# A change to a kernel

A Trainium2 kernel in raw Bass. Each change is traced through the code before it is run; then its result is given, and at the end why.

## The inputs

From the reference program:

~~~python
kernel_name = 'mk_prb_d1_jaxref_r2_24aaca'
_drawn_inputs = setup_inputs
def setup_inputs(seed: int=0):
    np.random.seed(seed)
    _w = jnp.asarray
    def _L0_attn_setup():
        import jax, jax.numpy as jnp
        import numpy as np
        EMB = 512
        HEADS = 16
        HEAD_DIM = EMB // HEADS
        key = jax.random.key(seed)
        ks = jax.random.split(key, 5)
        B, N = (2, 1024)
        x = jax.random.normal(ks[0], (B, N, EMB), dtype=jnp.float32)
        lim_qkv = 1.0 / np.sqrt(EMB)
        qkv_w = jax.random.uniform(ks[1], (3 * EMB, EMB), minval=-lim_qkv, maxval=lim_qkv, dtype=jnp.float32)
        qkv_b = jax.random.uniform(ks[2], (3 * EMB,), minval=-lim_qkv, maxval=lim_qkv, dtype=jnp.float32)
        proj_w = jax.random.uniform(ks[3], (EMB, EMB), minval=-lim_qkv, maxval=lim_qkv, dtype=jnp.float32)
        proj_b = jax.random.uniform(ks[4], (EMB,), minval=-lim_qkv, maxval=lim_qkv, dtype=jnp.float32)
        return {'x': x, 'qkv_w': qkv_w, 'qkv_b': qkv_b, 'proj_w': proj_w, 'proj_b': proj_b}
    _L0_attn_in = _L0_attn_setup()
    def _L0_ffn_setup():
        import jax, jax.numpy as jnp
        import numpy as np
        TOP_K = 2
        key = jax.random.key(seed)
        ks = jax.random.split(key, 6)
        B, S, D, E = (8, 2048, 512, 8)
        s = 1.0 / np.sqrt(D)
        return {'x': jax.random.normal(ks[0], (B, S, D), dtype=jnp.float32), 'Wr': jax.random.normal(ks[1], (D, E), dtype=jnp.float32) * s, 'br': jnp.zeros((E,), dtype=jnp.float32), 'W1': jax.random.normal(ks[2], (E, D, D), dtype=jnp.float32) * s, 'b1': jnp.zeros((E, D), dtype=jnp.float32), 'W2': jax.random.normal(ks[3], (E, D, D), dtype=jnp.float32) * s, 'b2': jnp.zeros((E, D), dtype=jnp.float32)}
    _L0_ffn_in = _L0_ffn_setup()
    _d = {'L0_attn_x': _L0_attn_in['x'], 'L0_attn_qkv_w': _L0_attn_in['qkv_w'], 'L0_attn_qkv_b': _L0_attn_in['qkv_b'], 'L0_attn_proj_w': _L0_attn_in['proj_w'], 'L0_attn_proj_b': _L0_attn_in['proj_b'], 'L0_ffn_Wr': _L0_ffn_in['Wr'], 'L0_ffn_br': _L0_ffn_in['br'], 'L0_ffn_W1': _L0_ffn_in['W1'], 'L0_ffn_b1': _L0_ffn_in['b1'], 'L0_ffn_W2': _L0_ffn_in['W2'], 'L0_ffn_b2': _L0_ffn_in['b2']}
    _x0 = _d['L0_attn_x']
    _d['L0_attn_x'] = jax.random.normal(jax.random.fold_in(jax.random.key(seed), 1), (4, 2048, 512), dtype=_x0.dtype)
    del _x0
    return _d
def setup_inputs(seed=0):
    import zlib
    import numpy as np
    out = dict(_drawn_inputs(seed))
    spreads = {'L0_ffn_br': (0.0, 0.1), 'L0_ffn_b1': (0.0, 0.1), 'L0_ffn_b2': (0.0, 0.1)}
    factors = {'L0_attn_qkv_w': 3.531, 'L0_attn_qkv_b': 4.175, 'L0_attn_proj_b': 3.037}
    for name, (base, spread) in spreads.items():
        noise = np.random.default_rng([zlib.crc32(name.encode()), seed]).standard_normal(out[name].shape)
        drawn = base * np.exp(spread * noise) if base else spread * noise
        out[name] = jnp.asarray(drawn.astype(out[name].dtype))
    for name, factor in factors.items():
        out[name] = (out[name] * factor).astype(out[name].dtype)
    return out
~~~

## The kernel

This version passes the check below. Parts that the changes do not touch are left out, as marked.

~~~python
import concourse.bass as bass
from concourse import mybir
from collections import namedtuple
from contextlib import ExitStack
F32 = mybir.dt.float32
F32R = mybir.dt.float32r
U32 = mybir.dt.uint32
ALU = mybir.AluOpType
ACT = mybir.ActivationFunctionType
AX = mybir.AxisListType
P = 128
B, N, C = 4, 2048, 512
H, D = 16, 32
E = 8
EPS = 1e-5
SCALE = float(D) ** -0.5
CC = C // P
TOK = 512
NCH = N // TOK
TT = TOK // P
HQ = H // 4
NQ = B * HQ
KT = N // P
def since(base, count):
    return max(base + count, 0) if isinstance(base, int) else base + count
Front = namedtuple("Front", "at space ident ident_ok ones unit_max row_max shift head_ld q_ld unit_ready bank_read max_done rows_ready "
                            "shift_done shift_ld ones_ok")
def next_place(nc):
    return -(-nc.sbuf_base // 32) * 32
def front_keys(front):
    return front.space[0:3 * D + 1, 0:4 * N].rearrange("p (h n) -> p h n", n=N)
def front_queries(front, qc):
    at = 4 * N + qc * 4 * TOK
    return front.space[0:3 * D + 1, at:at + 4 * TOK].rearrange("p (h n) -> p h n", n=TOK)
def dense_stage(nc, front, x, x0, wqkvT, qk_bT, v_b, wr, br, w1, b1T, w2, b2, proj_b, qh_d, ql_d, kh_d, kl_d, v_d, y_d):
    NW = 3 * C
    WP = 2 * C
    ORDER = ["qk"] * 8 + ["v"] * 4 + ["h", "h", "t"] * 4
    PER = {k: ORDER.count(k) for k in ("qk", "v", "h", "t")}
    ctx = ExitStack()
    with ctx:
        def sb(name, shape, dt):
            return ctx.enter_context(nc.sbuf_tensor(name, shape, dt))
        def sem(name):
            return ctx.enter_context(nc.semaphore(name))
        wq_flat = [front.space[:, i * CC * NW:(i + 1) * CC * NW] for i in range(2)]
        wq_hi, wq_lo = (w.rearrange("p (c n) -> p c n", n=NW) for w in wq_flat)
# ... lines 48 to 54 stand in the diff
        h_hi = sb("h_hi", [P, 2, TOK], F32R)
        h_lo = sb("h_lo", [P, 2, TOK], F32R)
        qk_hi = sb("qk_hi", [P, 2, TOK], F32R)
        qk_lo = sb("qk_lo", [P, 2, TOK], F32R)
        v_out = sb("v_out", [P, 2, C], F32)
        y_out = sb("y_out", [P, 2, C], F32)
        x_res = sb("x_res", [P, 2, C], F32)
        v_bias = sb("v_bias", [P, C], F32)
        p_bias = sb("p_bias", [P, C], F32)
        y_bias = sb("y_bias", [P, C], F32)
        qk_bias = sb("qk_bias", [P, 8], F32)
        b1_sb = sb("b1_sb", [P, 2, CC], F32)
        ident, ident_ok = front.ident, front.ident_ok
# ... lines 68 to 77 left out
        br_sb = sb("br_sb", [B, E], F32)
        score = sb("score", [B, E], F32)
        top = sb("top", [B, E], F32)
        top_i = sb("top_i", [B, E], U32)
# ... lines 82 to 87 stand in the diff
        stage_ld = [sem(f"stage_ld{i}") for i in range(2)]
        flat_ld = [sem(f"flat_ld{i}") for i in range(3)]
        w_hi_done, w_lo_done = sem("w_hi_done"), sem("w_lo_done")
        x_ld = [sem(f"x_ld{i}") for i in range(TT)]
        ln_step, var_summed, var_ready, rstd_done, ln_done = sem("ln_step"), sem("var_summed"), sem("var_ready"), sem("rstd_done"), sem("ln_done")
        ready = {k: sem(f"{k}_ready") for k in ("qk", "v", "h", "t")}
        t_hi, t_lo = sem("t_hi"), sem("t_lo")
        qk_hi_done, qk_lo_done = sem("qk_hi_done"), sem("qk_lo_done")
        v_done, gelu_done, h_hi_done, h_lo_done, h_used = (
            sem(n) for n in ("v_done", "gelu_done", "h_hi_done", "h_lo_done", "h_used"))
        emptied = {"qk": qk_lo_done, "v": v_done, "h": gelu_done, "t": t_lo}
        o_ready, y_added, y_done = sem("o_ready"), sem("y_added"), sem("y_done")
        qk_st = [sem(f"qk_st{i}") for i in range(2)]
        v_st = [sem(f"v_st{i}") for i in range(2)]
        y_st = [sem(f"y_st{i}") for i in range(2)]
        res_ld = [sem(f"res_ld{i}") for i in range(2)]
        b1_ld, bias_half, bias_done = sem("b1_ld"), sem("bias_half"), sem("bias_done")
        NPRE = CC * NW // WP
        NEXP = 2 * 2 * CC * C // WP
# ... lines 107 to 129 left out
                return o_ready, b * NCH * TT + i * TT
            return h_used, since(b * NCH * 7, i * 7 + max(j - 1, 0))
        def bank_of_t(n):
            return n if n < TT else (8 + 4 + 3 * (n % TT) + 2) % 4
# ... lines 134 to 144 stand in the diff
                sp.dma_start(x0_sb, x0).then_inc(x0_ld, 16)
                for t in range(TT):
                    sp.dma_start(xt[:, t, :], x[t * P:(t + 1) * P, :]).then_inc(x_ld[t], 16)
                sp.dma_start(wr_sb[:, :, :], wr.rearrange("(c p) e -> p c e", p=P)).then_inc(const_ld, 16)
# ... lines 149 to 159 left out
                for t in range(TT):
                    sp.wait_ge(ready["t"], t + 1)
                    sp.dma_start(xt[:, t, :], x[TOK + t * P:TOK + (t + 1) * P, :]).then_inc(x_ld[t], 16)
# ... lines 163 to 165 left out
                def load_piece(b, pick, m):
                    e, mat, c2 = m // 4, m // 2 % 2, m % 2
                    sp.wait_ge(w_lo_done, b * NEXP + NPRE + m - 1)
                    src = (w1, w2)[mat][bass.ds(pick[e], 1), c2 * 2 * P:(c2 + 1) * 2 * P, :]
                    sp.dma_start(stage[:, m % 2, :].rearrange("p (c n) -> p c n", n=C),
# ... lines 171 to 176 stand in the diff
                        sp.wait_ge(qk_st[i], B * NCH * 4 * 32)
                    for qc in range(2):
# ... lines 179 to 185 stand in the diff
                def turn(b, last):
                    def load_first_bias(pick):
                        sp.wait_ge(gelu_done, b * NCH * PER["h"])
                        for e in range(2):
                            sp.dma_start(b1_sb[:, e, :], b1T[bass.ds(pick[e], 1), :, :].rearrange("a p c -> (a p) c")).then_inc(b1_ld, 16)
                    def load_second_bias(pick):
                        sp.wait_ge(y_added, b * NCH * TT)
                        for e in range(2):
# ... lines 194 to 199 stand in the diff
                            sp.wait_ge(qk_lo_done, b * NCH * 8 + i * 8 + m + 1)
                            sp.dma_start(hi_d[bass.ds(b * HQ + m % 4, 1), :, dst].rearrange("a p n -> (a p) n"),
                                         qk_hi[:, m % 2, :].bitcast(F32)).then_inc(qk_st[m % 2], 16)
                            sp.dma_start(lo_d[bass.ds(b * HQ + m % 4, 1), :, dst].rearrange("a p n -> (a p) n"),
                                         qk_lo[:, m % 2, :].bitcast(F32)).then_inc(qk_st[m % 2], 16)
# ... lines 205 to 211 left out
                        for t in range(TT):
                            sp.wait_ge(v_done, b * NCH * TT + i * TT + t + 1)
# ... lines 214 to 223 left out
                        if not (last and i >= NCH - 2):
                            for t in range(TT):
                                sp.wait_ge(ready["t"], b * NCH * TT + i * TT + TT + t + 1)
                                sp.dma_start(xt[:, t, :], x[bass.ds(tok + 2 * TOK + t * P, P), :]).then_inc(x_ld[t], 16)
# ... lines 228 to 236 left out
                        for t in range(TT):
                            if i == 0 and t < 2:
                                sp.wait_ge(bias_half, b + 1)
                            else:
                                sp.wait_ge(y_added, b * NCH * TT + i * TT + t - 1)
# ... lines 242 to 251 left out
                sp.dma_start(front_queries(front, 0)[3 * D:3 * D + 1, :, :].bitcast(F32), front.shift[:, :].bitcast(F32)).then_inc(front.shift_ld, 16)
                for i in range(2):
                    sp.wait_ge(qk_st[i], B * NCH * 4 * 32)
# ... lines 255 to 257 left out
            def _(pool):
                pool.memset(ident[:, :], 0.0).then_inc(zeroed, 1)
                pool.wait_ge(zeroed, 1)
                pool.affine_select(out=ident[:, :], in_=ident[:, :], compare_op=ALU.not_equal, fill=1.0, base=0,
                                   pattern=[[-1, P]], channel_multiplier=1).then_inc(ident_ok, 1)
                def inverse_deviation(rows, cols, count):
                    pool.wait_ge(var_ready, count)
                    pool.tensor_tensor(rstd[0:rows, 0:cols], var_eps[0:rows, 0:cols], minus_half[0:rows, 0:cols],
# ... lines 266 to 271 left out
                def turn(b, last):
                    for i in range(NCH):
                        if not (last and i == NCH - 1):
                            inverse_deviation(P, TT, b * NCH + i + 3)
                        for j in range(8):
# ... lines 277 to 281 left out
                            if last and i == NCH - 1 and 2 <= j < 6:
                                pool.wait_ge(ready["v"], B * NCH * TT)
                                pool.wait_ge(h_lo_done, b * NCH * 8 + n + 1)
                                pool.memset(front_keys(front)[3 * D:3 * D + 1, j - 2, :].bitcast(F32), 1.0).then_inc(front.ones_ok, 1)
                                pool.wait_ge(front.ones_ok, j)
                        for t in range(TT):
# ... lines 288 to 290 left out
                            pool.wait_ge(y_added, b * NCH * TT + n + 1)
# ... lines 292 to 295 left out
            def _(act):
                def transposed_hi(b, n, s, t):
                    act.wait_ge(ready["t"], b * NCH * TT + n + 1)
                    act.activation(xnT_hi[:, s, :, t * P:(t + 1) * P],
                                   rot[bank_of_t(n)][:, :].rearrange("p (c n) -> p c n", n=P), ACT.Copy).then_inc(t_hi, 1)
                def expert(b, m):
                    act.wait_ge(stage_ld[m % 2], 16 * (2 if m % 2 else 1) + 16 * (NEXP // 2 * b + m // 2 + 1))
                    if not is_first(b):
                        if m < 2:
                            act.wait_ge(ready["h"], b * NCH * 8 - 4)
                        elif m < 4:
                            act.wait_ge(h_used, b * NCH * 7 - 3)
                        elif m < 6:
                            act.wait_ge(ready["h"], b * NCH * 8)
# ... lines 310 to 313 left out
                for k in range(NPRE):
# ... lines 315 to 318 left out
                    act.activation(wq_hi[:, :, k * PW:(k + 1) * PW], pre_place[k], ACT.Copy).then_inc(w_hi_done, 1)
                def turn(b, last):
                    for i in range(NCH):
                        for m in range(8):
                            n = i * 8 + m
                            act.wait_ge(ready["qk"], b * NCH * 8 + n + 1)
                            if n == 0:
                                act.wait_ge(const_ld, 80)
                            act.wait_ge(qk_st[m % 2], since(b * NCH * 4 * 32, (n // 2) * 32))
                            act.activation(qk_hi[:, m % 2, :], rot[m % 4][:, :], ACT.Identity,
# ... lines 329 to 333 left out
                        for j in range(8):
# ... lines 335 to 337 left out
                            act.wait_ge(ready["h"], b * NCH * 8 + n + 1)
                            act.wait_ge(h_lo_done, since(b * NCH * 8, n - 1))
                            act.activation(h_f[:, j % 2, :], rot[bank_of_h(j, last and i == NCH - 1)][:, :], ACT.Gelu,
                                           bias=b1_sb[:, j // 4, j % 4:j % 4 + 1]).then_inc(gelu_done, 1)
# ... lines 342 to 351 left out
                act.wait_ge(front.rows_ready, 1)
                act.activation(front.shift[:, :], rot[0][0:4 * TT, 0:P], ACT.Copy, scale=-1.0).then_inc(front.shift_done, 1)
            @block.vector
            def _(dve):
                dve.wait_ge(x0_ld, 16)
                def combine(rows, cols, stepped, count):
                    r, c = slice(0, rows), slice(0, cols)
# ... lines 359 to 363 left out
                    dve.scalar_tensor_tensor(out=mean_gap[r, c], in0=mean_gap[r, c], scalar=C / 4.0, in1=mean_gap[r, c],
# ... lines 365 to 369 left out
                    dve.tensor_scalar(var_eps[r, c], var_eps[r, c], 1.0 / C, EPS, ALU.mult, ALU.add).then_inc(var_ready, 1)
# ... lines 371 to 384 left out
                def transposed_lo(b, n, s, t):
                    dve.wait_ge(t_hi, b * NCH * TT + n + 1)
                    dst = slice(t * P, (t + 1) * P)
                    dve.tensor_tensor(xnT_lo[:, s, :, dst], rot[bank_of_t(n)][:, :].rearrange("p (c n) -> p c n", n=P),
                                      xnT_hi[:, s, :, dst].bitcast(F32), ALU.subtract).then_inc(t_lo, 1)
# ... lines 390 to 396 stand in the diff
                                             scalar=0.5 if m // 2 % 2 else 1.0,
                                             in1=we_flat[0][:, m * WP:(m + 1) * WP].bitcast(F32),
                                             op0=ALU.mult, op1=ALU.subtract).then_inc(w_lo_done, 1)
# ... lines 400 to 407 left out
                dve.tensor_copy(x0T[:, :, :], rot[0][:, 0:CC * B].rearrange("p (c b) -> p c b", b=B)).then_inc(x0_sbd, 1)
                for t in range(TT):
                    norm_apply(0, 0, t)
                for k in range(NPRE):
# ... lines 412 to 415 left out
                    dve.tensor_tensor(wq_lo[:, :, k * PW:(k + 1) * PW], pre_place[k],
                                      wq_hi[:, :, k * PW:(k + 1) * PW].bitcast(F32), ALU.subtract).then_inc(w_lo_done, 1)
                    if k == 2:
                        dve.wait_ge(x0_sc, 1)
                        dve.wait_ge(const_ld, 80)
                        dve.tensor_tensor(score[:, :], acc[0][0:B, 0:E], br_sb[:, :], ALU.add).then_inc(x0_step, 1)
# ... lines 422 to 433 left out
                def turn(b, last):
                    for i in range(NCH):
                        for m in range(8):
                            n = i * 8 + m
                            dve.wait_ge(qk_hi_done, b * NCH * 8 + n + 1)
                            dve.wait_ge(qk_st[m % 2], since(b * NCH * 4 * 32, (n // 2) * 32))
                            dve.scalar_tensor_tensor(out=qk_lo[:, m % 2, :], in0=rot[m % 4][:, :], scalar=qk_bias[:, m:m + 1],
                                                     in1=qk_hi[:, m % 2, :].bitcast(F32), op0=ALU.add,
                                                     op1=ALU.subtract).then_inc(qk_lo_done, 1)
                            if i == 0 and is_first(b) and m in FIRST_M:
# ... lines 444 to 449 stand in the diff
                                elif m == 5:
                                    norm_combine(b, i + 1)
                                elif m >= 6:
                                    norm_apply(b, i + 1, 2 * (m - 6))
                                    norm_apply(b, i + 1, 2 * (m - 6) + 1)
                        for t in range(TT):
                            n = i * TT + t
# ... lines 457 to 462 stand in the diff
                            if end:
                                units(first_unit(j), UNITS[j][0])
                            dve.wait_ge(gelu_done, b * NCH * 8 + n + 1)
                            dve.wait_ge(*used_hidden(b, i, j))
# ... lines 467 to 472 stand in the diff
                                expert_lo(b, FIRST_J[j])
                            if i == 0 and not is_first(b) and j in LATE_J:
                                expert_lo(b, LATE_J[j])
# ... lines 476 to 479 left out
                        for t in range(TT):
                            n = i * TT + t
                            dve.wait_ge(o_ready, b * NCH * TT + n + 1)
                            dve.wait_ge(res_ld[t % 2], b * (NCH * TT // 2 + 1) * 16 + (n // 2 + 2) * 16)
# ... lines 484 to 495 stand in the diff
            def _(pe):
                pe.wait_ge(ident_ok, 1)
                pe.wait_ge(x0_norm, 1)
                for c in range(CC):
                    last_op = pe.transpose(rot[0][:, c * B:(c + 1) * B], x0_sb[:, c * P:(c + 1) * P], ident[0:B, 0:B])
                last_op.then_inc(x0_tr, 1)
                pe.wait_ge(x0_sbd, 1)
                def transpose_tile(b, n, t):
                    pe.wait_ge(ln_done, b * NCH * TT + n + 1)
                    for c in range(CC):
                        op = pe.transpose(rot[bank_of_t(n)][:, c * P:(c + 1) * P], xt[:, t, c * P:(c + 1) * P], ident[:, :])
                    op.then_inc(ready["t"], 1)
                def split_product(out, pairs, start, stop):
                    for k, ((lh, ll), (rh, rl)) in enumerate(pairs):
                        pe.matmul(out, lh, rh, start=start and k == 0, stop=False)
                        pe.matmul(out, lh, rl, start=False, stop=False)
                        op = pe.matmul(out, ll, rh, start=False, stop=stop and k == len(pairs) - 1)
                    return op
                for t in range(TT):
                    transpose_tile(0, t, t)
                pe.wait_ge(const_ld, 80)
                for c in range(CC):
                    last_op = pe.matmul(acc[0][0:B, 0:E], x0T[:, c, :], wr_sb[:, c, :], start=(c == 0), stop=(c == CC - 1))
# ... lines 519 to 534 stand in the diff
                        if j < 8:
                            if j < 2:
                                pe.wait_ge(v_done, B * NCH * TT - 3 + j)
                            else:
                                pe.wait_ge(gelu_done, B * NCH * 8 - 8 + j - 1)
                            e, cols = j // 4, slice(j % 4 * P, (j % 4 + 1) * P)
# ... lines 541 to 557 stand in the diff
                                                   k == 0, k == 7)
                                if k == 7:
                                    op.then_inc(o_ready, 1)
                                elif t == TT - 1:
# ... lines 562 to 574 stand in the diff
                        pe.wait_ge(t_hi, b * NCH * TT + (i + 1) * TT)
                        pe.wait_ge(t_lo, b * NCH * TT + (i + 1) * TT)
                        u = 0
                        for m in range(8):
                            if i == 0 and is_first(b):
                                pe.wait_ge(w_lo_done, m * P // PW + 1)
# ... lines 581 to 596 stand in the diff
                            continue
                        for j in range(9):
                            if j < 8:
                                if i == 0:
                                    pe.wait_ge(w_lo_done, b * NEXP + NPRE + j // 4 * 4 + 2)
                                pe.wait_ge(*used_bank(b, i, u, last))
                                e, cols = j // 4, slice(j % 4 * P, (j % 4 + 1) * P)
                                split_product(rot[u % 4][:, :], [((we_hi[:, e, 0, c, cols], we_lo[:, e, 0, c, cols]), (xnT_hi[:, s, c, :], xnT_lo[:, s, c, :]))
                                                                 for c in range(CC)], True, True).then_inc(ready["h"], 1)
# ... lines 606 to 611 left out
                            if j > 0:
# ... lines 613 to 617 left out
                                for t in range(TT):
                                    if k == 0 and i == 0 and is_first(b):
                                        pe.wait_ge(x0_step, 1)
                                    if k == 0:
                                        pe.wait_ge(y_added, since(b * NCH * TT, i * TT + t + 1 - TT))
                                    rows = slice(t * P, (t + 1) * P)
                                    op = split_product(acc[t][:, :], [((h_hi[:, k % 2, rows], h_lo[:, k % 2, rows]),
# ... lines 625 to 632 left out
def attention_stage(nc, front, qh_d, ql_d, kh_d, kl_d, v_d, inv_d, o_d, proj_wT, y_d, out):
    R = 3 * D
    QC = N // TOK
    UN = 4 * TT * (N // 512)
    NP = KT // 2
    QR = 4 * TOK // P
# ... lines 639 to 651 left out
    with ctx:
        def sb(name, shape, dt):
            return ctx.enter_context(nc.sbuf_tensor(name, shape, dt))
        def sem(name):
            return ctx.enter_context(nc.semaphore(name))
        keys1_at = next_place(nc)
        keys1 = sb("k_x1", [P, 4, N], F32R)
        queries_at = next_place(nc)
        queries = [sb(f"q_x{i}", [P, 4, TOK], F32R) for i in range(2, QC)]
        k_x = [front_keys(front), keys1[0:R + 1, :, :]]
        q_x = [front_queries(front, i) for i in range(2)] + [q[0:R + 1, :, :] for q in queries]
        v_sb = [sb(f"v_sb{i}", [P, KT, P], F32) for i in range(2)]
        p_sb = sb("p_sb", [P, SLOTS, 4, TOK], F32)
        p_pair = sb("p_pair", [P, 4, 4, TOK], F32)
        ident, ones, unit_max, row_max, shift = front.ident, front.ones, front.unit_max, front.row_max, front.shift
        o_raw = sb("o_raw", [P, TOK], F32)
        sum_raw = sb("sum_raw", [P, TOK], F32)
        o_inv = sb("o_inv", [P, TOK], F32)
        sum_t = sb("sum_t", [P, QR], F32)
        inv_t = sb("inv_t", [P, QR], F32)
        st_ps = [ctx.enter_context(nc.psum_tensor(f"st_ps{i}", [P, TOK], F32)) for i in range(SB)]
        mx_ps = [ctx.enter_context(nc.psum_tensor(f"mx_ps{i}", [P, 512], F32)) for i in range(RING)]
        o_ps = ctx.enter_context(nc.psum_tensor("o_ps", [P, TOK], F32))
        def old_keys(piece):
            return front.space[:, piece * CC * TOK:(piece + 1) * CC * TOK].rearrange("p (c n) -> p c n", n=TOK)
        def unrounded(name, at):
            return nc.alloc_sbuf_tensor_at(name, [P, CC, TOK], F32, offset=at)[:, :, :]
        piece = CC * TOK * 4
# ... lines 680 to 688 left out
        w_ld, w_hi_done, w_lo_done = sem("w_ld"), sem("w_hi_done_c"), sem("w_lo_done_c")
        first_ld, first_hi, last_joined = sem("first_ld"), sem("first_hi"), sem("last_joined")
        o_ld = [sem(f"o_ld{i}") for i in range(NCH)]
        y_ld = [sem(f"y_ld{i}") for i in range(NCH)]
        out_st = [sem(f"out_st{i}") for i in range(NCH)]
        hi_done, lo_done, prod_done, out_added = sem("hi_done"), sem("lo_done"), sem("prod_done"), sem("out_added")
        k_ld = [sem(f"k_ld{i}") for i in range(2)]
        q_ld = front.q_ld
        v_ld = [sem(f"v_ld{i}") for i in range(2)]
        shift_ld, o_st = front.shift_ld, sem("o_st")
        ones_ok, unit_ready, bank_read, max_done = front.ones_ok, front.unit_ready, front.bank_read, front.max_done
        st_ready, rows_ready = sem("st_ready"), front.rows_ready
        pv_done, sum_done = sem("pv_done"), sem("sum_done")
        exp_done, o_copied, shift_done = sem("exp_done"), sem("o_copied"), front.shift_done
        inv_done, o_done = sem("inv_done"), sem("o_done")
        pair_done, joined = sem("pair_done"), sem("joined")
        sum_ld, inv_st, inv_ld = sem("sum_ld"), sem("inv_st"), sem("inv_ld")
# ... lines 706 to 710 left out
        FIRST = sum(s.count("U") for s in STEPS[AHEAD:])
        PARTS_AT = [at for _, _, _, at in PARTS]
        FILLS = [(j, i, step) for j in range(NP) for i, step in enumerate(STEPS[j]) if step in "UTZ"]
        PLACE = {(j, i): p for p, (j, i, _) in enumerate(FILLS)}
        PLACES = -(-len(FILLS) // RING) * RING
        TURNED = [p for p, (_, _, step) in enumerate(FILLS) if step == "T"][0]
        UNIT_PLACE = [p for p, (j, _, step) in enumerate(FILLS) if step == "U" and j >= AHEAD]
# ... lines 718 to 759 left out
        with nc.Block() as block:
            @block.sync
            def _(sp):
                def load_keys(it, u, h, part):
                    sp.dma_start(k_x[u][part * D:(part + 1) * D, h, :].bitcast(F32),
                                 (kh_d, kh_d, kl_d)[part][it, h * D:(h + 1) * D, :]).then_inc(k_ld[u], 16)
# ... lines 766 to 768 left out
                def load_query_part(it, qc, part):
                    src = (qh_d, ql_d, qh_d)[part]
                    sp.dma_start(q_x[qc][part * D:(part + 1) * D, :, :].bitcast(F32),
                                 src[it, :, qc * TOK:(qc + 1) * TOK].rearrange("(h d) n -> d h n", d=D)).then_inc(q_ld[qc], 16)
# ... lines 773 to 779 left out
                def spread_sums(read):
                    sp.wait_ge(bank_read, read)
                    sp.dma_start(sum_t[:, :], sum_raw[0:P:D, :]).then_inc(sum_ld, 16)
# ... lines 783 to 785 left out
                def spread_inverse(count):
# ... lines 787 to 789 left out
                    for h in range(4):
                        sp.dma_start(o_inv[h * D:(h + 1) * D, :], inv_d[h, :].partition_broadcast(D)).then_inc(inv_ld, 16)
# ... lines 792 to 800 left out
                def turn(L, first, last):
                    for g in range(G):
                        u, qc = g // QC, g % QC
# ... lines 804 to 817 left out
                        def load_out(part, score):
                            sp.wait_ge(st_ready, L * G * SK + g * SK + score)
                            rows = slice(part * P, (part + 1) * P)
                            if qc == 0:
                                sp.dma_start(w_f[:, part, :], proj_wT[rows, :]).then_inc(w_ld, 16)
                            elif qc == 1:
                                sp.dma_start(o_first[:, part, :], o_d[part, :, 0:TOK]).then_inc(first_ld, 16)
                            elif qc == 2:
                                sp.wait_ge(pv_done, (L * G + QC) * KT)
                                sp.dma_start(y_in[0][:, part, :], y_d[rows, :]).then_inc(y_ld[0], 16)
                            else:
                                sp.dma_start(o_in[1][:, part, :], o_d[part, :, TOK:2 * TOK]).then_inc(o_ld[1], 16)
# ... lines 830 to 850 left out
                def load_o(b, i):
                    sp.dma_start(o_in[i], o_d[bass.ds(b * HQ, HQ), :, i * TOK:(i + 1) * TOK].rearrange("q p n -> p q n")).then_inc(o_ld[i], 16)
                def load_y(b, i):
                    sp.dma_start(y_in[i], y_d[bass.ds(b * N + i * TOK, TOK), :].rearrange("(t p) n -> p t n", p=P)).then_inc(y_ld[i], 16)
                def store_out(b, i):
                    sp.wait_ge(out_added, b * NCH * TT + (i + 1) * TT)
                    sp.dma_start(out[bass.ds(b * N + i * TOK, TOK), :].rearrange("(t p) n -> p t n", p=P), y_in[i]).then_inc(out_st[i], 16)
# ... lines 858 to 955 left out
            def _(act):
                def turn_shift(count):
                    act.wait_ge(rows_ready, count)
# ... lines 959 to 1007 left out
            def _(dve):
                def unit(base, n):
                    dve.wait_ge(unit_ready, base + n + 1)
                    dve.reduce_max(unit_max[:, n // 4, n % 4:n % 4 + 1], mx_ps[UNIT_PLACE[n] % RING][:, :], AX.X).then_inc(bank_read, 1)
                def rows(count, read):
                    dve.wait_ge(bank_read, read)
                    dve.wait_ge(rows_ready, count - 1)
                    dve.reduce_max(row_max[:, :], unit_max[:, :, :], AX.X).then_inc(max_done, 1)
                def gather(groups, at, place, read):
                    dve.wait_ge(sum_done, groups * NS + PARTS_BY[at])
                    if at == PARTS_AT[0]:
                        if not (isinstance(groups, int) and groups == 0):
                            dve.wait_ge(sum_ld, groups * 16)
                        dve.tensor_copy(sum_raw[:, :], mx_ps[place % RING][:, :]).then_inc(bank_read, 1)
                    else:
                        dve.wait_ge(bank_read, read)
                        dve.tensor_tensor(sum_raw[:, :], mx_ps[place % RING][:, :], sum_raw[:, :], ALU.add).then_inc(bank_read, 1)
# ... lines 1025 to 1091 left out
                def turn(L, first, last):
                    for g in range(G):
                        for j in range(NP):
# ... lines 1095 to 1100 left out
                            units = 0
                            for i, step in enumerate(STEPS[j]):
                                if step == "U":
                                    n, units = unit_at(j, i), units + 1
                                    if not (last and g + ahead >= G):
                                        if n == 0:
                                            dve.wait_ge(max_done, L * G + g + 2)
# ... lines 1108 to 1150 left out
            def _(pe):
                def emptied(L, g, place, first, last):
                    if place - RING == TURNED:
                        pe.wait_ge(shift_done, L * G + g + 2)
                    elif not (first and reads(g, place - RING, first, last) == 0):
                        pe.wait_ge(bank_read, read_count(L, g, place - RING, first, last))
                def unit(n, u, qc):
                    h, t, kc = n // (4 * TT), n // 4 % TT, n % 4
                    pe.matmul(mx_ps[UNIT_PLACE[n] % RING][:, :], q_x[qc][0:R, h, t * P:(t + 1) * P], k_x[u][0:R, h, kc * 512:(kc + 1) * 512],
                              start=True, stop=True).then_inc(unit_ready, 1)
# ... lines 1161 to 1163 left out
                def values(L, n, u, kt):
                    pe.wait_ge(exp_done, L * G * SK + 4 * n + 4)
                    for h in range(4):
                        rows = slice(h * D, (h + 1) * D)
# ... lines 1168 to 1182 left out
                def out_product(i, t, n, bank):
                    c, rows = n // 3, slice(t * P, (t + 1) * P)
# ... lines 1185 to 1206 left out
                def turn(L, first, last):
                    for g in range(G):
                        u, qc = g // QC, g % QC
# ... lines 1210 to 1288 left out
def block_kernel(nc, x, qkv_wT, qk_bT, v_b, proj_wT, proj_b, wr, br, w1, b1T, w2, b2, out):
    def scratch(name, shape):
        return nc.dram_tensor(name, shape, F32, kind="Internal").ap()
    qh_d, ql_d, kh_d, kl_d, o_d = (scratch(n, (NQ, P, N)) for n in ("q_hi_d", "q_lo_d", "k_hi_d", "k_lo_d", "o_d"))
# ... lines 1293 to 1298 left out
    with ctx:
        front = Front(at=next_place(nc),
                      space=ctx.enter_context(nc.sbuf_tensor("front", [P, 4 * N + 2 * 4 * TOK], F32R)),
                      ident=ctx.enter_context(nc.sbuf_tensor("ident", [P, P], F32)),
                      ident_ok=ctx.enter_context(nc.semaphore("ident_ok")),
                      unit_max=ctx.enter_context(nc.sbuf_tensor("unit_max", [P, 4 * TT, N // 512], F32)),
                      row_max=ctx.enter_context(nc.sbuf_tensor("row_max", [P, 4 * TT], F32)),
                      ones=ctx.enter_context(nc.sbuf_tensor("ones", [P, D], F32)),
                      shift=ctx.enter_context(nc.sbuf_tensor("shift", [4 * TT, P], F32R)),
                      rows_ready=ctx.enter_context(nc.semaphore("rows_ready")),
                      shift_done=ctx.enter_context(nc.semaphore("shift_done")),
                      shift_ld=ctx.enter_context(nc.semaphore("shift_ld")),
                      head_ld=[ctx.enter_context(nc.semaphore(f"head_ld{i}")) for i in range(4)],
                      q_ld=[ctx.enter_context(nc.semaphore(f"q_ld{i}")) for i in range(N // TOK)],
                      unit_ready=ctx.enter_context(nc.semaphore("unit_ready")),
                      bank_read=ctx.enter_context(nc.semaphore("bank_read")),
                      max_done=ctx.enter_context(nc.semaphore("max_done")),
                      ones_ok=ctx.enter_context(nc.semaphore("ones_ok")))
# ... lines 1317 to 1345 left out
~~~

## The check

Each version is built for the chip and then run in the instruction-level simulator with its race detector on. The run must end, and the outputs must be finite and agree with the reference within bounds. A version can fail by a data race, a semaphore race, a deadlock, NaN or inf, wrong values, a read of memory that it has not written, or a refusal by the build. The simulator fills memory that was never written with NaN and refuses most reads of bytes that still belong to an earlier tile.

## Change 1, to the kernel above

~~~diff
--- before.py
+++ after.py
@@ -48,7 +48,9 @@
         we_hi = sb("we_hi", [P, 2, 2, CC, C], F32R)
         we_lo = sb("we_lo", [P, 2, 2, CC, C], F32R)
         stage = sb("stage", [P, 2, WP], F32)
+        xt_at = next_place(nc)
         xt = sb("xt", [P, TT, C], F32)
+        old_xt = nc.alloc_sbuf_tensor_at("old_xt", [P, N], F32R, offset=xt_at)
         xnT_hi = sb("xnT_hi", [P, 2, CC, TOK], F32R)
         xnT_lo = sb("xnT_lo", [P, 2, CC, TOK], F32R)
         h_f = sb("h_f", [P, 2, TOK], F32)
@@ -82,6 +84,7 @@
         top_row = sb("top_row", [1, B * E], U32)
         rot = [ctx.enter_context(nc.psum_tensor(f"rot{i}", [P, 512], F32)) for i in range(4)]
         acc = [ctx.enter_context(nc.psum_tensor(f"acc{i}", [P, 512], F32)) for i in range(TT)]
+        early_ld = [sem(f"early_ld{i}") for i in range(3)]
         const_ld, x0_ld, row_ld, zeroed = (sem(n) for n in ("const_ld", "x0_ld", "row_ld", "zeroed"))
         x0_norm, x0_tr, x0_sbd, x0_sc, x0_step, x0_top = (
             sem(n) for n in ("x0_norm", "x0_tr", "x0_sbd", "x0_sc", "x0_step", "x0_top"))
@@ -134,11 +137,21 @@
         def bank_of_h(j, end):
             return j % 2 if end else (8 + 4 + 3 * (j // 2) + j % 2) % 4
         UN = 4 * TT * (N // 512)
-        UNITS = [(0, 0)] * 3 + [(4, 8)] * 5 + [(0, 4)]
+        EARLY_HEADS = 2
+        EARLY_UNITS = EARLY_HEADS * UN // 4
+        UNITS_OF = [0] * 2 + [4] * 6 + [2] * 4
         AHEAD_UNITS = 16
-        assert sum(sum(u) for u in UNITS) == UN
+        UNITS = [(0, 0)] * 3 + [(2, 6)] * 5 + [(0, 8)]
+        TURN_AT = 8
+        assert sum(UNITS_OF) == EARLY_UNITS and sum(sum(u) for u in UNITS) == UN - EARLY_UNITS + AHEAD_UNITS
         def first_unit(j):
-            return sum(sum(u) for u in UNITS[:j])
+            return EARLY_UNITS + sum(sum(u) for u in UNITS[:j])
+        def unit_bank(n):
+            return acc[n % 4] if n < EARLY_UNITS else rot[2 + n % 2]
+        assert first_unit(TURN_AT - 1) == UN
+        free = NCH % 2
+        early_q = xnT_lo[0:3 * D, free, :, :]
+        early_k = [xnT_hi[0:3 * D, free, :, :].rearrange("p c n -> p (c n)"), old_xt[0:3 * D, :]]
         with nc.Block() as block:
             @block.sync
             def _(sp):
@@ -171,6 +184,17 @@
                                  src.rearrange("a (c p) n -> (a p) c n", p=P)).then_inc(stage_ld[m % 2], 16)
                 for m in range(2):
                     load_piece(0, picked(0), m)
+                def load_early():
+                    for i in range(2):
+                        sp.wait_ge(qk_st[i], NCH * 4 * 32)
+                    sp.wait_ge(ready["h"], B * NCH * 8 - 8)
+                    sp.wait_ge(ready["t"], B * NCH * TT)
+                    for part, src in enumerate((qh_d, ql_d, qh_d)):
+                        sp.dma_start(early_q[part * D:(part + 1) * D, :, :].bitcast(F32),
+                                     src[0, :, 0:TOK].rearrange("(h d) n -> d h n", d=D)).then_inc(early_ld[2], 16)
+                    for h in range(EARLY_HEADS):
+                        for part, src in enumerate((kh_d, kh_d, kl_d)):
+                            sp.dma_start(early_k[h][part * D:(part + 1) * D, :].bitcast(F32), src[0, h * D:(h + 1) * D, :]).then_inc(early_ld[h], 16)
                 def load_front():
                     sp.wait_ge(ready["v"], B * NCH * TT)
                     for i in range(2):
@@ -179,7 +203,7 @@
                         for part, src in enumerate((qh_d, ql_d, qh_d)):
                             sp.dma_start(front_queries(front, qc)[part * D:(part + 1) * D, :, :].bitcast(F32),
                                          src[0, :, qc * TOK:(qc + 1) * TOK].rearrange("(h d) n -> d h n", d=D)).then_inc(front.q_ld[qc], 16)
-                        for h in range(2 * qc, 2 * qc + 2):
+                        for h in range(EARLY_HEADS * (1 - qc), EARLY_HEADS * (1 - qc) + 2):
                             for part, src in enumerate((kh_d, kh_d, kl_d)):
                                 sp.dma_start(front_keys(front)[part * D:(part + 1) * D, h, :].bitcast(F32),
                                              src[0, h * D:(h + 1) * D, :]).then_inc(front.head_ld[h], 16)
@@ -194,6 +218,8 @@
                             sp.dma_start(x_res[:, e, :], b2[bass.ds(pick[e], 1), :].rearrange("a n -> (a n)").partition_broadcast(P)).then_inc(res_ld[e], 16)
                     for i in range(NCH):
                         tok = b * N + i * TOK
+                        if last and i == NCH - 1:
+                            load_early()
                         for m in range(8):
                             hi_d, lo_d = ((qh_d, ql_d), (kh_d, kl_d))[m // 4]
                             dst = slice(i * TOK, (i + 1) * TOK)
@@ -390,7 +416,7 @@
                 def units(start, count):
                     for n in range(start, start + count):
                         dve.wait_ge(front.unit_ready, n + 1)
-                        dve.reduce_max(front.unit_max[:, n % UN // 4, n % 4:n % 4 + 1], rot[2 + n % 2][:, :], AX.X).then_inc(front.bank_read, 1)
+                        dve.reduce_max(front.unit_max[:, n % UN // 4, n % 4:n % 4 + 1], unit_bank(n)[:, :], AX.X).then_inc(front.bank_read, 1)
                 def expert_lo(b, m):
                     dve.wait_ge(w_hi_done, NEXP * b + NPRE + m + 1)
                     dve.scalar_tensor_tensor(out=we_flat[1][:, m * WP:(m + 1) * WP], in0=stage[:, m % 2, :],
@@ -444,6 +470,8 @@
                                 expert_lo(b, FIRST_M[m])
                             if i == 0 and not is_first(b) and m in LATE_M:
                                 expert_lo(b, LATE_M[m])
+                            if last and i == NCH - 1:
+                                units(sum(UNITS_OF[:m]), UNITS_OF[m])
                             if not (last and i == NCH - 1):
                                 if 1 <= m < 5:
                                     norm_stats(b, i + 1, m - 1)
@@ -457,6 +485,8 @@
                             dve.wait_ge(ready["v"], b * NCH * TT + n + 1)
                             dve.wait_ge(v_st[t % 2], since(b * NCH * TT // 2 * 16, (n // 2) * 16))
                             dve.tensor_tensor(v_out[:, t % 2, :], rot[t % 4][:, :], v_bias[:, :], ALU.add).then_inc(v_done, 1)
+                            if last and i == NCH - 1:
+                                units(sum(UNITS_OF[:8 + t]), UNITS_OF[8 + t])
                         end = last and i == NCH - 1
                         for j in range(8):
                             n = i * 8 + j
@@ -467,6 +497,10 @@
                             dve.tensor_copy(h_hi[:, j % 2, :], h_f[:, j % 2, :]).then_inc(h_hi_done, 1)
                             if end:
                                 units(first_unit(j) + UNITS[j][0], UNITS[j][1])
+                            if end and j == TURN_AT - 2:
+                                dve.wait_ge(front.bank_read, UN)
+                                dve.reduce_max(front.row_max[:, :], front.unit_max[:, :, :], AX.X).then_inc(front.max_done, 1)
+                                dve.wait_ge(front.max_done, 1)
                             if j % 2 and not (last and i == NCH - 1):
                                 transposed_lo(b, i * TT + TT + j // 2, (i + 1) % 2, j // 2)
                             if i == 0 and is_first(b) and j in FIRST_J:
@@ -484,12 +518,7 @@
                             dve.wait_ge(y_st[t % 2], since(b * NCH * TT // 2 * 16, (n // 2) * 16))
                             dve.tensor_tensor(y_out[:, t % 2, :], acc[t][:, :], x_res[:, t % 2, :], ALU.add).then_inc(y_added, 1)
                             if end:
-                                units(first_unit(8) + t, 1)
-                        if end:
-                            dve.wait_ge(front.bank_read, UN)
-                            dve.reduce_max(front.row_max[:, :], front.unit_max[:, :, :], AX.X).then_inc(front.max_done, 1)
-                            dve.wait_ge(front.max_done, 1)
-                            units(UN, AHEAD_UNITS)
+                                units(first_unit(8) + UNITS[8][1] // TT * t, UNITS[8][1] // TT)
                 for b in range(B):
                     turn(b, b == B - 1)
             @block.tensor
@@ -519,16 +548,35 @@
                 last_op.then_inc(x0_sc, 1)
                 def unit(n):
                     qc, h, t, kc = n // UN, n % UN // (4 * TT), n // 4 % TT, n % 4
-                    if n % UN == 0:
+                    early = n < EARLY_UNITS
+                    if n == 0:
+                        pe.wait_ge(early_ld[2], 48)
+                    if n == EARLY_UNITS or n == UN:
                         pe.wait_ge(front.q_ld[qc], 48)
                     if n % (4 * TT) == 0:
-                        pe.wait_ge(front.head_ld[h], 48)
-                    if n < 2:
-                        pe.wait_ge(v_done, B * NCH * TT - 1 + n)
+                        pe.wait_ge(early_ld[h] if early else front.head_ld[h], 48)
+                    if n < 4:
+                        pe.wait_ge(y_added, B * NCH * TT - 2 * TT + n + 1)
+                    elif early:
+                        pe.wait_ge(front.bank_read, n - 3)
+                    elif n < EARLY_UNITS + 2:
+                        pe.wait_ge(v_done, B * NCH * TT - 1 + n - EARLY_UNITS)
                     else:
                         pe.wait_ge(front.bank_read, n - 1)
-                    pe.matmul(rot[2 + n % 2][:, :], front_queries(front, qc)[0:3 * D, h, t * P:(t + 1) * P],
-                              front_keys(front)[0:3 * D, h, kc * 512:(kc + 1) * 512], start=True, stop=True).then_inc(front.unit_ready, 1)
+                    queries = early_q if early else front_queries(front, qc)
+                    keys = early_k[h] if early else front_keys(front)[0:3 * D, h, :]
+                    pe.matmul(unit_bank(n)[:, :], queries[0:3 * D, h, t * P:(t + 1) * P], keys[:, kc * 512:(kc + 1) * 512],
+                              start=True, stop=True).then_inc(front.unit_ready, 1)
+                def with_units(out, pairs, u):
+                    n = sum(UNITS_OF[:u])
+                    for c in range(CC):
+                        op = split_product(out, pairs[c:c + 1], c == 0, c == CC - 1)
+                        if c < CC - 1:
+                            for k in range(UNITS_OF[u] * c // CC, UNITS_OF[u] * (c + 1) // CC):
+                                unit(n + k)
+                    for k in range(UNITS_OF[u] * (CC - 1) // CC, UNITS_OF[u]):
+                        unit(n + k)
+                    return op
                 def last_hidden(s):
                     for j in range(9):
                         n = first_unit(j)
@@ -541,17 +589,21 @@
                             for c in range(CC):
                                 op = split_product(rot[bank_of_h(j, True)][:, :], [((we_hi[:, e, 0, c, cols], we_lo[:, e, 0, c, cols]),
                                                                                     (xnT_hi[:, s, c, :], xnT_lo[:, s, c, :]))], c == 0, c == CC - 1)
-                                if UNITS[j][0]:
-                                    unit(n + c)
+                                for k in range(UNITS[j][0] * c // CC, UNITS[j][0] * (c + 1) // CC):
+                                    unit(n + k)
                             op.then_inc(ready["h"], 1)
                         n += UNITS[j][0]
                         if j > 0:
                             k = j - 1
                             pe.wait_ge(h_hi_done, B * NCH * 8 - 8 + k + 1)
                             pe.wait_ge(h_lo_done, B * NCH * 8 - 8 + k + 1)
+                            if j == TURN_AT:
+                                pe.wait_ge(front.max_done, 1)
+                                pe.wait_ge(gelu_done, B * NCH * 8 - 1)
+                                pe.transpose(rot[0][0:4 * TT, 0:P], front.row_max[:, :], ident[:, :]).then_inc(front.rows_ready, 1)
                             for t in range(TT):
-                                if k == 0:
-                                    pe.wait_ge(y_added, B * NCH * TT - 2 * TT + t + 1)
+                                if k == 0 and t == 0:
+                                    pe.wait_ge(front.bank_read, EARLY_UNITS)
                                 rows = slice(t * P, (t + 1) * P)
                                 op = split_product(acc[t][:, :], [((h_hi[:, k % 2, rows], h_lo[:, k % 2, rows]),
                                                                    (we_hi[:, k // 4, 1, k % 4, :], we_lo[:, k // 4, 1, k % 4, :]))],
@@ -562,13 +614,8 @@
                                     op.then_inc(h_used, 1)
                                 for m in range(UNITS[j][1] * t // TT, UNITS[j][1] * (t + 1) // TT):
                                     unit(n + m)
-                    for n in range(UN, UN + 2):
-                        unit(n)
-                    pe.wait_ge(front.max_done, 1)
-                    pe.wait_ge(gelu_done, B * NCH * 8 - 1)
-                    pe.transpose(rot[0][0:4 * TT, 0:P], front.row_max[:, :], ident[:, :]).then_inc(front.rows_ready, 1)
-                    for n in range(UN + 2, UN + AHEAD_UNITS):
-                        unit(n)
+                    for h in range(4):
+                        pe.wait_ge(front.head_ld[h], 48)
                 def turn(b, last):
                     for i in range(NCH):
                         s = i % 2
@@ -581,16 +628,22 @@
                             if m > 0:
                                 pe.wait_ge(*used_bank(b, i, u, last))
                             cols = slice(m * P, (m + 1) * P)
-                            split_product(rot[u % 4][:, :], [((wq_hi[:, c, cols], wq_lo[:, c, cols]), (xnT_hi[:, s, c, :], xnT_lo[:, s, c, :]))
-                                                             for c in range(CC)], True, True).then_inc(ready["qk"], 1)
+                            pairs = [((wq_hi[:, c, cols], wq_lo[:, c, cols]), (xnT_hi[:, s, c, :], xnT_lo[:, s, c, :])) for c in range(CC)]
+                            if last and i == NCH - 1:
+                                with_units(rot[u % 4][:, :], pairs, u).then_inc(ready["qk"], 1)
+                            else:
+                                split_product(rot[u % 4][:, :], pairs, True, True).then_inc(ready["qk"], 1)
                             u += 1
                         if i == 0 and is_first(b):
                             pe.wait_ge(w_lo_done, NPRE)
                         for t in range(TT):
                             pe.wait_ge(*used_bank(b, i, u, last))
                             rows = slice(t * P, (t + 1) * P)
-                            split_product(rot[u % 4][:, :], [((xnT_hi[:, s, c, rows], xnT_lo[:, s, c, rows]), (wq_hi[:, c, 2 * C:], wq_lo[:, c, 2 * C:]))
-                                                             for c in range(CC)], True, True).then_inc(ready["v"], 1)
+                            pairs = [((xnT_hi[:, s, c, rows], xnT_lo[:, s, c, rows]), (wq_hi[:, c, 2 * C:], wq_lo[:, c, 2 * C:])) for c in range(CC)]
+                            if last and i == NCH - 1:
+                                with_units(rot[u % 4][:, :], pairs, u).then_inc(ready["v"], 1)
+                            else:
+                                split_product(rot[u % 4][:, :], pairs, True, True).then_inc(ready["v"], 1)
                             u += 1
                         if last and i == NCH - 1:
                             last_hidden(s)
~~~

### Trace

Step 1, hunks in order.
- `xt_at`, `old_xt`: a second F32R name, [128, 2048], over `xt`.
- `early_ld`: three DMA semaphores.
- Constants: `EARLY_UNITS`, `UNITS_OF`, a new `UNITS`, `TURN_AT`, `unit_bank`, `early_q` in `xnT_lo` slot `free`, `early_k` in `xnT_hi` slot `free` and `old_xt`.
- SP: `load_early`; `load_front` takes heads 2,3 first, then 0,1; the call sits before the m loop of the last chunk.
- DVE: `units` reads `unit_bank(n)`; calls after each qk and v tile; the row maximum moves to j == 6; the tail units become two per t.
- PE: `unit` with new banks and waits, `with_units`, the transpose moved to j == 8, the tail replaced by four `head_ld` waits, qk and v products split by c in the last chunk.

Step 2, arithmetic. UN = 4*4*4 = 64 and EARLY_UNITS = 2*64//4 = 32. UNITS_OF sums to 24 + 8 = 32. UNITS sums to 5*8 + 8 = 48 = 64 - 32 + 16. `first_unit(7)` = 32 + 4*8 = 64, so both asserts hold. Units 0..79 are issued as before, which leaves the final `unit_ready` and `bank_read` at 80 for the next stage.

Step 3, the aliases. `xt` is [128, 4, 512] F32, 8192 bytes per partition; `old_xt` is 2048 elements of 4 bytes, also 8192, and ends where `xt` ends. `xnT_hi[0:96, 0]` flattens 4*512 = 2048 columns, one key row. `early_q` is [96, 4, 512], head by token. The next `sb` call gets the same base whether or not the fixed-place allocation moves it. How the builder treats a fixed-place name after the stage's context closes is not printed; the attention stage makes such names too.

Step 4, are those bytes dead when `load_early` writes them? NCH = 4 gives free = 0. The last chunk i = 3 uses s = 1. The last readers of slot 0 are the hidden products of b = 3, i = 2, and the last brings `ready["h"]` to 3*32 + 3*8 = 120. The code waits `B * NCH * 8 - 8` = 120. Matmuls complete in program order by the Trainium skill's TensorE page, so the earlier qk and v reads are covered. `transposed_lo` read `xnT_hi` slot 0 before `t_lo`, which PE awaited. For `xt`, all 64 transposes are awaited by `ready["t"]` >= 64, each after its own `ln_done`; no normalisation follows in the last chunk. Both regions are free.

Step 5, is the DRAM source complete? It reads `qh_d[0]`, `ql_d[0]`, `kh_d[0]`, `kl_d[0]`, written in batch 0 by m = 0 and m = 4. Per parity a chunk adds 4*32 = 128, so batch 0 ends at 512, and the wait is `NCH * 4 * 32` = 512. Could a later pair supply part of that count? ACT and DVE wait `qk_st` >= (n//2)*32 before refilling a slot, so pair 17 is issued only after 512 is reached. No mixing. Stores of batch 3 still running go to indices 12..15, disjoint.

Step 6, does SP block? It reaches the call after chunk 2's work; chunk 3's transposes belong to chunk 2's order, and `ready["h"]` 120 depends on nothing in chunk 3. Some SP lines of that chunk are left out; the printed waits there concern nothing in chunk 3. Each `early_ld` gets three DMAs, 48, matching both PE waits.

Step 7, early units on PE. u = 2: after c = 0,1,2 come units 0,1,2, and unit 3 follows c = 3. Unit n < 4 waits `y_added` >= 57+n, which is the chunk 2 read of acc[n] (48 + 8 + n + 1). Unit 4 in u = 3 waits `bank_read` >= 1, the read of unit 0 from acc[0]. For two units, c = 1 gives one and the tail range(1, 2) one. `then_inc` still falls on the last product of the group, and unit banks differ from `rot[u % 4]`, so no open group's written bits are cleared.

Step 8, can this interleaving deadlock? DVE reads units 0..3 after qk_lo of m = 2, which needs `ready["qk"]` from a product before unit 3. PE at u = 3 needs reads 1..4, all in DVE's m = 2 group. u = 7 holds 20..23 and needs reads 17..20, the m = 6 group. u = 8: units 24, 25 need 21, 22, from m = 7. u = 10: 28, 29 need 25, 26, reads after v tile 0. u = 11: 30, 31 need 27, 28, from tile 1. PE always waits on an earlier DVE group. SP issues the early loads before chunk 3's qk stores, so DVE's `qk_st` waits do not close a cycle.

Step 9, handing acc back. At j = 1, k = 0, t = 0 PE waits `bank_read` >= 32, every early unit read. The removed per-t `y_added` waits are carried by units 0..3 on the same queue. DVE reaches 32 after v tile 3, needing no hidden work.

Step 10, units from 32. Unit 32 waits `q_ld[0]` and `head_ld[2]`; 48 waits `head_ld[3]`; 64 waits `q_ld[1]` and `head_ld[0]`, the heads `load_front` now loads second. Unit 32 uses rot[2] after `v_done` 63 (v tile 2, bank 2); unit 33 uses rot[3] after 64. Unit 34 waits 33, the read of 32. Hidden tiles use rot[0] and rot[1] only.

Step 11, j = 3. PE issues 32, 33 in the hidden group, then 34..39 split 1,2,1,2. DVE reads 32, 33 before the gelu wait and 34..39 after h_hi(3), which needs the hidden slot used by k = 1, done at PE j = 2. Unit 36 waits for read 35: reachable. At j = 4 unit 40 waits 39, inside DVE's j = 3 group. The pattern repeats to j = 7 with 64..71.

Step 12, row maximum. DVE after j = 6 has read 56..63, waits `bank_read` 64, reduces, then waits `max_done` 1 before unit 64 overwrites `unit_max[:, 0]`. The same-engine hazard is fenced both ways. PE at j = 8 waits `max_done` and `gelu_done` 127, which is 120 + 7, gelu of j = 6, the last reader of rot[0]; j = 7 is in rot[1]. ACT reads rot[0] only after `rows_ready`.

Step 13, tail. Units 72..79, two per t; unit 74 waits 73, the read of 72, done after y tile 0, which needs `o_ready` of t = 0, the `x_res` load that SP makes from `y_added`, and an earlier y store. `first_unit(8)` = 72 on both sides. The four final `head_ld` waits cover head 1, which no unit tests.

Step 14, operand rules. PE reads [96, 128] and [96, 512] F32R from partition 0; the DMA targets begin at 0, 32, 64; DVE has one PSUM input. Nothing is refused by rule.

Step 15, weighing. No fault was found. The riskiest new access is the DMA into `old_xt` and `xnT` slot 0, closed by `sp.wait_ge(ready["h"], B * NCH * 8 - 8)` and `sp.wait_ge(ready["t"], B * NCH * TT)`. What remains open is the allocator's handling of the alias and the omitted SP lines. The forecast is a pass.

Verdict before the run: it passes the check (chance of passing: 87 in 100).

### Result

The version passed the check. It also gave the right result on a Trainium2 chip.

## Why change 1 passed

A near version failed with a data race:

~~~text
PsumBankConflict: PSUM bank conflict (core 0): DVE READ(rot2) and the earlier PE WRITE(rot2) both use PSUM bank 2, partitions 0-31, and nothing orders them: the earlier instruction is PE instruction #5560 and engine DVE is only synchronized with PE instructions through #5555.
Prior Instruction I-11424 :  PE Matmult wait:S[bank_read]>=33 out=[dt.float32@rot2_set:[[512, 128], [1, 512]]] in=[dt.float32r@front_set+5120:[[12288, 96], [1, 512]], dt.float32r@front_set+9216:[[12288, 96], [1, 128]]] start_tensor_calc=True stop_tensor_calc=True tile_size=(128, 128) tile_position=(0, 0)  update:S[unit_ready]++1
[cut]
~~~

From that version to this one:

~~~diff
--- before.py
+++ after.py
@@ -590,6 +590,6 @@
                                 op = split_product(rot[bank_of_h(j, True)][:, :], [((we_hi[:, e, 0, c, cols], we_lo[:, e, 0, c, cols]),
                                                                                     (xnT_hi[:, s, c, :], xnT_lo[:, s, c, :]))], c == 0, c == CC - 1)
-                                if UNITS[j][0]:
-                                    unit(n + c)
+                                for k in range(UNITS[j][0] * c // CC, UNITS[j][0] * (c + 1) // CC):
+                                    unit(n + k)
                             op.then_inc(ready["h"], 1)
                         n += UNITS[j][0]
~~~

The easiest break was the change from four to two hidden-group units, `UNITS = [(0, 0)] * 3 + [(2, 6)] * 5 + [(0, 8)]`, in a loop of four `c` steps. `for k in range(UNITS[j][0] * c // CC, UNITS[j][0] * (c + 1) // CC)` issues one unit at c = 1 and one at c = 3: units 32 and 33 at j = 3. `n += UNITS[j][0]` then starts the next part at 34.

The near version called `unit(n + c)` for every c. It issued 32 to 35, then 34 and 35 again. The repeated 34 has the same wait, `bank_read` >= 33, already met by the read of 32, so nothing holds it behind the read of 34. DVE's read of 34 waits only for `unit_ready` 35, which the first copy supplies. The message's write is unit 34: output rot2, wait 33, keys at 5120 (head 2, kc 2), queries at 9216. It does not say which copy. Likely it is the second: counting matmuls, that copy is five after the hidden product that raises `ready["h"]`, matching #5555 and #5560.

The deciding rule is in the code: `unit_ready` and `bank_read` count units, so each must be issued once. The Trainium skill's PSUM page supplies the hazard of two engines in one bank and quadrant.

The trace in hindsight. The forecast was right. Step 11 decided it: units 32 and 33 in the hidden group, then 34 to 39 split 1, 2, 1, 2, with each wait tied to the read before it. Step 2 supplied the totals. Step 11 stated the issued units without walking the c range that yields one at c = 1 and one at c = 3, the very place the near version broke.



Step 3 left the builder's handling of the fixed-place `old_xt` open, and step 6 rested partly on left-out SP lines. The pass settles both for the build and the simulator; the right result on a chip was reported separately.

To carry over. When a change alters how many counted operations are spread over a fixed inner loop, list the indices each trip issues and check that every index appears exactly once. A repeat reuses an already satisfied wait and shifts the consumer's semaphore count.
